# A change to a kernel

A Trainium2 kernel in Tile. Each change is traced through the code before it is run; then its result is given, and at the end why.

## The inputs

From the reference program:

~~~python
kernel_name = 'mk_conv_preact_d2_conv_nchw96_fb47f2'
~~~

The reference program's inputs, by name, type and shape:

~~~text
x: float32 [8, 96, 128, 128]
L0_conv_W_is: float32 [384, 96, 1, 3]
L0_conv_b_is: float32 [384]
L0_conv_W_ss: float32 [384, 96, 3]
L0_conv_b_ss: float32 [384]
L1_conv_dec_filters: float32 [384, 1, 6, 6]
L1_conv_rec_w: float32 [96, 4, 6, 6]
L1_conv_ln_w: float32 [96]
L1_conv_ln_b: float32 [96]
L1_conv_se_w1: float32 [18, 288]
L1_conv_se_b1: float32 [18]
L1_conv_se_w2: float32 [288, 18]
L1_conv_se_b2: float32 [288]
L1_conv_in_proj_w: float32 [384, 96]
L1_conv_conv_w: float32 [192, 1, 3, 3]
L1_conv_conv_b: float32 [192]
L1_conv_x_proj_w: float32 [4, 38, 192]
L1_conv_dt_w: float32 [4, 192, 6]
L1_conv_dt_b: float32 [4, 192]
L1_conv_A_logs: float32 [768, 16]
L1_conv_Ds: float32 [768]
L1_conv_out_norm_w: float32 [192]
L1_conv_out_norm_b: float32 [192]
L1_conv_out_proj_w: float32 [96, 192]
~~~

## The kernel

This version passes the check below. Parts that the changes do not touch are left out, as marked.

~~~python
from contextlib import ExitStack
import concourse.bass as bass
import concourse.tile as tile
from concourse import mybir
from concourse._compat import with_exitstack
F32 = mybir.dt.float32
AF = mybir.ActivationFunctionType
ALU = mybir.AluOpType
AX = mybir.AxisListType
PSUM = bass.MemoryType.PSUM
DRAM = bass.MemoryType.DRAM
B, C, H, W = 8, 96, 128, 128
H2, W2 = H // 2, W // 2
L = H2 * W2
DI = 192
NS = 16
NG = 3
RB = 4
NBLK = H // RB
RC = 32
RA = 8
HALF = 32
CH = 512
NCHK = L // CH
GN = 2
GN_EPS = 1e-5
LN_EPS = 1e-5
def group_norm_affine(nc, small, psum, gmat, eps, stats, scale, bias, tag):
    mv = small.tile([C, B, 2], F32, name=f"mv_{tag}")
    for b in range(B):
        nc.vector.bn_aggr(mv[:, b, :], stats[:, b, :, :].rearrange("p n s -> p (n s)"))
    mean = small.tile([C, B], F32, name=f"mean_{tag}")
    nc.vector.tensor_copy(mean, mv[:, :, 0])
    gm_ps = psum.tile([C, B], F32, name=f"gm_ps_{tag}", tag="gn_ps")
    nc.tensor.matmul(gm_ps, gmat, mean, start=True, stop=True)
    gm = small.tile([C, B], F32, name=f"gm_{tag}")
    nc.vector.tensor_copy(gm, gm_ps)
    d = small.tile([C, B], F32, name=f"d_{tag}")
# ... lines 39 to 41 left out
    gv_ps = psum.tile([C, B], F32, name=f"gv_ps_{tag}", tag="gn_ps")
    nc.tensor.matmul(gv_ps, gmat, d, start=True, stop=True)
    std = small.tile([C, B], F32, name=f"std_{tag}")
    nc.scalar.activation(std, gv_ps, AF.Sqrt, bias=eps[:C])
    nc.vector.reciprocal(scale, std)
    nc.vector.scalar_tensor_tensor(bias, gm, -1.0, scale, ALU.mult, ALU.mult)
@with_exitstack
def forward_kernel(ctx: ExitStack, tc: tile.TileContext, i, out):
    nc = tc.nc
    dram = ctx.enter_context(tc.tile_pool(name="dram", bufs=1, space=DRAM))
    x1_d = dram.tile([B, C, H, W], F32, name="x1_d")
    per_image = lambda name, shape: [dram.tile(shape, F32, name=f"{name}{b}") for b in range(B)]
    hi_d = per_image("hi_d", [NG, 96, L])
    ll_d = per_image("ll_d", [C, L])
    u_d = per_image("u_d", [2, DI, L])
    sz_d = per_image("sz_d", [DI, L])
    bc_d = per_image("bc_d", [4, 2 * NS, L])
    dt_d = per_image("dt_d", [128, L])
    yf_d = per_image("yf_d", [128, 3, L])
    y_d = per_image("y_d", [2, DI, L])
    const = ctx.enter_context(tc.tile_pool(name="const", bufs=1))
    def load(name, shape):
        t = const.tile(shape, F32, name=f"{name}_sb")
        nc.sync.dma_start(t, i[name])
        return t
    gmat = load("gmat", [C, C])
    rep = load("rep", [C, NG, 128])
    eps = const.tile([128, 1], F32, name="eps")
    nc.vector.memset(eps, GN_EPS)
    pooled = const.tile([96, NG, B], F32, name="pooled")
    attn = const.tile([128, NG, B], F32, name="attn")
    scr = const.tile([128, NG, B], F32, name="scr")
    bir = const.tile([128, NG, B], F32, name="bir")
    with ExitStack() as s:
        wp = s.enter_context(tc.tile_pool(name="l0w", bufs=1))
        blk = s.enter_context(tc.tile_pool(name="l0blk", bufs=2))
        gp = s.enter_context(tc.tile_pool(name="l0g", bufs=2))
        xsrc = i["x"].rearrange("b c h w -> c b h w")
        x1dst = x1_d.rearrange("b c h w -> c b h w")
        wq = wp.tile([128, 4, 3, 128], F32, name="wq")
        nc.vector.memset(wq, 0.0)
        def place(lanes, chunk, src):
            for m in range(3):
                nc.sync.dma_start(wq[lanes, chunk, m, 0:96], src[:, m, :])
                nc.sync.dma_start(wq[lanes, chunk, m, 96:128], src[:, 3, 32 * m:32 * m + 32])
        for tap in range(3):
            place(slice(0, 96), tap, i["wss"][:, tap])
        for tap in range(2):
            place(slice(96, 128), tap, i["wis"][0:32, tap])
            place(slice(64 * tap, 64 * tap + 64), 3, i["wis"][32:96, tap])
        for m in range(3):
            nc.vector.memset(wq[64:96, 3, m, 0:32], 0.0)
# ... lines 94 to 96 left out
        gb = wp.tile([128, 2, 3], F32, name="gb")
# ... lines 98 to 101 left out
        gbias = wp.tile([128, 3], F32, name="gbias")
        nc.vector.tensor_add(gbias, gb[:, 0, :], gb[:, 1, :])
        st0 = wp.tile([C, B, NBLK, 6], F32, name="st0")
        st1 = wp.tile([C, B, NBLK, 6], F32, name="st1")
        for k in range(NBLK):
            xb = blk.tile([128, B, RB * W], F32, name="xb")
# ... lines 108 to 110 left out
        sc0 = wp.tile([C, B], F32, name="sc0")
        bi0 = wp.tile([C, B], F32, name="bi0")
        with tc.tile_pool(name="gn0ps", bufs=2, space=PSUM) as ps:
            group_norm_affine(nc, wp, ps, gmat, eps, st0, sc0, bi0, "g0")
        scq = wp.tile([128, 2, B], F32, name="scq")
        biq = wp.tile([128, 2, B], F32, name="biq")
# ... lines 117 to 120 left out
        hx = [wp.tile([128, RB, B, W + 2], F32, name=f"hx{j}") for j in range(2)]
        x2 = [wp.tile([128, RB, B, W + 1], F32, name=f"x2{j}") for j in range(2)]
        for t in (*hx, *x2):
            nc.gpsimd.memset(t, 0.0)
        cst = wp.tile([C, B, W], F32, name="cst")
        nc.vector.memset(cst, 0.0)
        ps = s.enter_context(tc.tile_pool(name="l0ps", bufs=2, space=PSUM))
        for k in range(NBLK):
            rows = slice(k * RB, (k + 1) * RB)
            xb = blk.tile([128, B, RB * W], F32, name="xb")
            nc.sync.dma_start(xb[0:96], xsrc[:, :, rows, :])
            nc.sync.dma_start(xb[96:128], xsrc[0:32, :, rows, :])
            xs = blk.tile([128, B, RB * W], F32, name="xs")
# ... lines 134 to 143 left out
            x1b = blk.tile([C, B, RB * W], F32, name="x1b")
            for r in range(RB):
                hn = hk[:, r + 1] if r + 1 < RB else hx[(k + 1) % 2][:, 0]
                for hf in range(2):
                    bs = slice(4 * hf, 4 * hf + 4)
                    pg = [ps.tile([128, 4, W], F32, name=f"pg{m}") for m in range(3)]
# ... lines 150 to 155 left out
                    gt = [gp.tile([C, 4, W], F32, name=f"gate{m}") for m in range(3)]
                    gg = gp.tile([C, 4, W], F32, name="gate3")
# ... lines 158 to 166 left out
                    th = gp.tile([C, 4, W], F32, name="th")
                    nc.scalar.activation(th, cc, AF.Tanh)
                    hv = hn[0:96, bs, 1:W + 1]
                    nc.vector.tensor_mul(hv, o, th)
                    nc.gpsimd.tensor_add(x1b[:, bs, r * W:(r + 1) * W], xb[0:96, bs, r * W:(r + 1) * W], hv)
            for b in range(B):
                nc.vector.bn_stats(st1[:, b, k, :], x1b[:, b, :])
            nc.sync.dma_start(x1dst[:, :, rows, :], x1b)
        sc1 = wp.tile([C, B], F32, name="sc1")
        bi1 = wp.tile([C, B], F32, name="bi1")
        with tc.tile_pool(name="gn1ps", bufs=2, space=PSUM) as pn:
            group_norm_affine(nc, wp, pn, gmat, eps, st1, sc1, bi1, "g1")
            for g in range(NG):
                for src, dst in ((sc1, scr), (bi1, bir)):
                    pr = pn.tile([128, B], F32, name="pr", tag="gn_ps")
                    nc.tensor.matmul(pr, rep[:, g, :], src, start=True, stop=True)
                    nc.vector.tensor_copy(dst[:, g, :], pr)
    with ExitStack() as s:
        wp = s.enter_context(tc.tile_pool(name="bw", bufs=1))
        wd = wp.tile([128, 27, 128], F32, name="wd")
        winT = wp.tile([C + 1, 2 * DI], F32, name="winT")
        wc = wp.tile([C + 1, 9, DI], F32, name="wc")
        cen = wp.tile([C, C], F32, name="cen")
        nc.sync.dma_start(cen, i["ident"][0:C, 0:C])
        nc.vector.tensor_scalar_add(cen, cen, -1.0 / C)
        om = wp.tile([C, C], F32, name="om")
        nc.vector.memset(om, 1.0 / C)
        with tc.tile_pool(name="setup", bufs=1) as su, tc.tile_pool(name="setps", bufs=1, space=PSUM) as sps:
            eye4 = su.tile([128, 32], F32, name="eye4")
            nc.sync.dma_start(eye4, i["eye4"])
            wl = su.tile([128, 27 * 4], F32, name="wl")
            nc.sync.dma_start(wl, i["dec"])
            nc.vector.tensor_tensor(
                wd.rearrange("p t (f c) -> p (t f) c", c=32),
                wl.unsqueeze(2).to_broadcast([128, 27 * 4, 32]),
                eye4.unsqueeze(1).to_broadcast([128, 27 * 4, 32]), ALU.mult)
            lnw = su.tile([C, 2], F32, name="lnw")
            nc.sync.dma_start(lnw[:, 0:1], i["ln_w"])
            nc.sync.dma_start(lnw[:, 1:2], i["ln_b"])
            w0 = su.tile([C, 2 * DI], F32, name="w0")
            nc.sync.dma_start(w0, i["winT"])
            nc.vector.tensor_scalar_mul(winT[0:C], w0, lnw[:, 0:1])
            pb = sps.tile([1, 2 * DI], F32, name="pb")
            nc.tensor.matmul(pb, lnw[:, 1:2], w0, start=True, stop=True)
            rb = su.tile([1, 2 * DI], F32, name="rb")
            nc.vector.tensor_copy(rb, pb)
            nc.sync.dma_start(winT[C:C + 1, :], rb)
            cwb = su.tile([C + 1, 9, DI], F32, name="cwb")
            nc.sync.dma_start(cwb, i["conv_w"].unsqueeze(0).to_broadcast([C + 1, 9, DI]))
            nc.vector.tensor_tensor(wc, cwb, winT[:, 0:DI].unsqueeze(1).to_broadcast([C + 1, 9, DI]), ALU.mult)
            cb = su.tile([C + 1, DI], F32, name="cb")
            nc.sync.dma_start(cb[C:C + 1, :], i["conv_b"].rearrange("d o -> o d"))
            nc.vector.tensor_add(wc[C:C + 1, 4, :], wc[C:C + 1, 4, :], cb[C:C + 1, :])
        sg = s.enter_context(tc.tile_pool(name="bsg", bufs=10))
        io = s.enter_context(tc.tile_pool(name="bio", bufs=2))
        bcp = s.enter_context(tc.tile_pool(name="bbc", bufs=3))
        sp = s.enter_context(tc.tile_pool(name="bs", bufs=2))
        psh = s.enter_context(tc.tile_pool(name="bpsh", bufs=3, space=PSUM))
        psy = s.enter_context(tc.tile_pool(name="bpsy", bufs=1, space=PSUM))
        ps = s.enter_context(tc.tile_pool(name="bps", bufs=2, space=PSUM))
        stores = []
        def run(step):
            due = stores[:]
            stores.clear()
            step()
            for dst, src in due:
                nc.sync.dma_start(dst, src)
        def short(name):
            return sg.tile([128, 512], F32, name=name, tag="short")
        xw = wp.tile([128, 2, 2, 128], F32, name="xw")
        nc.vector.memset(xw, 0.0)
        for odr in range(2):
            bc0, dt0 = (0, 64) if odr == 0 else (64, 0)
            for kk in range(2):
                k = odr + 2 * kk
# ... lines 242 to 249 left out
        ident = wp.tile([128, 128], F32, name="ident")
        nc.sync.dma_start(ident, i["ident"])
        dtrow = [64, 0, 96, 32]
        dw = wp.tile([128, 2, 3, 128], F32, name="dw")
        nc.vector.memset(dw, 0.0)
        one = wp.tile([1, 1], F32, name="one")
        nc.vector.memset(one, 1.0)
        onecol = wp.tile([128, 1], F32, name="onecol")
        nc.vector.memset(onecol, 0.0)
        av = wp.tile([128, 2, 3, NS], F32, name="av")
        for k in range(4):
            r, p, h0 = dtrow[k], k // 2, k % 2
            nc.sync.dma_start(onecol[r + 6:r + 7, :], one)
            for q in range(3):
                ds = slice(64 * ((q + h0) % 3), 64 * ((q + h0) % 3) + 64)
                hs = slice(64 * h0, 64 * h0 + 64)
                nc.sync.dma_start(dw[r:r + 6, p, q, hs], i["dt_wT"][k, :, ds])
                nc.sync.dma_start(dw[r + 6:r + 7, p, q, hs], i["dt_b"][k, ds, :].rearrange("d o -> o d"))
                nc.sync.dma_start(av[hs, p, q, :], i["A_logs"][k, ds, :])
        nc.scalar.activation(av, av, AF.Exp)
        nc.vector.tensor_scalar_mul(av, av, -1.0)
        parts = ((0, 128), (128, 64))
        on = wp.tile([128, 128], F32, name="on")
        nc.vector.memset(on, 1.0 / DI)
        ceny = wp.tile([128, 2, DI], F32, name="ceny")
# ... lines 275 to 278 left out
        dsk = wp.tile([128, 2, 4], F32, name="dsk")
        dsum = wp.tile([128, 2], F32, name="dsum")
        onw = wp.tile([128, 2, 2], F32, name="onw")
        wo = wp.tile([128, 2, C], F32, name="wo")
        wow = wp.tile([128, 2, 2, C], F32, name="wow")
        for part_i, (d0, m) in enumerate(parts):
            nc.sync.dma_start(dsk[0:m, part_i, :], i["DsT"][d0:d0 + m, :])
            nc.vector.tensor_reduce(dsum[0:m, part_i:part_i + 1], dsk[0:m, part_i, :], AX.X, ALU.add)
            nc.sync.dma_start(onw[0:m, part_i, 0:1], i["out_norm_w"][d0:d0 + m, :])
            nc.sync.dma_start(onw[0:m, part_i, 1:2], i["out_norm_b"][d0:d0 + m, :])
            nc.sync.dma_start(wo[0:m, part_i, :], i["woutT"][d0:d0 + m, :])
            for j in range(2):
                nc.vector.tensor_scalar_mul(wow[0:m, part_i, j, :], wo[0:m, part_i, :],
                                            onw[0:m, part_i, j:j + 1])
        xp = wp.tile([C + 1, H2 + 2, W2 + 2], F32, name="xp")
        nc.vector.memset(xp, 0.0)
        nc.vector.memset(xp[C:C + 1, 1:H2 + 1, 1:W2 + 1], 1.0)
        turn_u = wp.tile([128, W2, HALF], F32, name="turn_u")
        turn_y = wp.tile([128, H2, HALF], F32, name="turn_y")
        turn_r = wp.tile([128, H2, HALF], F32, name="turn_r")
        tc.no_sync_barrier()
        nc.scalar.preload_act_table_set("natural_log_exp_and_others")
        tc.no_sync_barrier()
        def analysis(b):
            x1v = x1_d[b].rearrange("c (r two) w -> two c r w", two=2)
            part = io.tile([96, NG, L // 512], F32, name="part")
            def bands(j, g, lls):
                cs = slice(32 * g, 32 * g + 32)
                lo, hi = max(RA * j, 1), min(RA * j + RA + 1, H2)
                l0, l1 = lo - RA * j, hi + 1 - RA * j
                raw = io.tile([128, RA + 2, W], F32, name="raw")
                for q in range(4):
                    nc.sync.dma_start(raw[32 * q:32 * q + 32, l0:l1, :], x1v[q % 2, cs, lo - 1:hi, :])
                ph = io.tile([128, RA + 2, W2 + 2], F32, name="ph")
                for px in range(2):
                    p = slice(64 * px, 64 * px + 64)
                    nc.scalar.activation(ph[p, l0:l1, 1:W2 + 1], raw[p, l0:l1, px::2], AF.Identity,
                                         scale=scr[p, g, b:b + 1], bias=bir[p, g, b:b + 1])
                    a, z = (2, W2) if px == 0 else (1, W2 - 1)
                    nc.scalar.copy(ph[p, l0:l1, 0:1], ph[p, l0:l1, a:a + 1])
                    nc.scalar.copy(ph[p, l0:l1, W2 + 1:W2 + 2], ph[p, l0:l1, z:z + 1])
                for q in range(4):
                    p = slice(32 * q, 32 * q + 32)
                    if j == 0:
                        nc.scalar.copy(ph[p, 0, :], ph[p, 2 - q % 2, :])
                    if j == H2 // RA - 1:
                        nc.scalar.copy(ph[p, RA + 1, :], ph[p, RA - q % 2, :])
                pd = ps.tile([128, RA, W2], F32, name="pd", tag="mm")
                for tap in range(9):
                    ty, tx = divmod(tap, 3)
                    nc.tensor.matmul(pd, wd[:, 9 * g + tap, :], ph[:, ty:ty + RA, tx:tx + W2],
                                     start=(tap == 0), stop=(tap == 8))
                pdf = pd.rearrange("p r w -> p (r w)")
                his = short("his")
                nc.scalar.activation(his[0:96], pdf[0:96], AF.Copy, accum_out=part[:, g, j:j + 1])
                nc.scalar.copy(lls[cs], pdf[96:128])
                nc.scalar.dma_start(hi_d[b][g, :, 512 * j:512 * j + 512], his[0:96])
            def norm(j, lls):
                pm = ps.tile([C, 512], F32, name="pm", tag="mm")
# ... lines 338 to 342 left out
                pv = ps.tile([C, 512], F32, name="pv", tag="mm")
# ... lines 344 to 346 left out
                nc.vector.tensor_mul(xp[0:C, 1 + 8 * j:9 + 8 * j, 1:W2 + 1],
                                     xc[0:C].rearrange("p (r w) -> p r w", w=W2),
                                     pv.rearrange("p (r w) -> p r w", w=W2))
            def silu(dst, pre, m):
                e = short("e")
                nc.scalar.activation(e[0:m], pre, AF.Exp, scale=-1.0)
                nc.scalar.activation(e[0:m], e[0:m], AF.Ln, bias=1.0)
                nc.scalar.activation(e[0:m], e[0:m], AF.Exp, scale=-1.0)
                nc.vector.tensor_mul(dst[0:m], pre, e[0:m])
            us = {}
            def project(j, part_i):
                d0, m = parts[part_i]
                o = slice(512 * j, 512 * j + 512)
                pc = ps.tile([m, 8, W2], F32, name="pc", tag="mm")
# ... lines 361 to 370 left out
                pz = ps.tile([m, 8, W2], F32, name="pz", tag="mm")
# ... lines 372 to 376 left out
            def x_proj(odr, rhs, at):
                bp, dp = (slice(0, 64), slice(64, 128)) if odr == 0 else (slice(64, 128), slice(0, 64))
                px = ps.tile([128, 512], F32, name="px", tag="mm")
                for part_i, (d0, m) in enumerate(parts):
                    nc.tensor.matmul(px, xw[0:m, odr, part_i, :], rhs[part_i], start=(part_i == 0), stop=(part_i == 1))
                bcs = short("bcs")
                nc.scalar.copy(bcs[bp], px[bp])
                nc.scalar.activation(bcs[dp], px[dp], AF.Identity, bias=onecol[dp])
                for dst, src in ((bc_d[b][odr], bcs[bp.start:bp.start + 32]),
                                 (bc_d[b][odr + 2], bcs[bp.start + 32:bp.start + 64]),
                                 (dt_d[b][dp], bcs[dp])):
                    nc.scalar.dma_start(at(dst), src if odr == 0 else src.rearrange("p (w h) -> p w h", h=HALF))
            def rows_done(j):
                x_proj(0, [us[0], us[1][0:64]], lambda d: d[:, 512 * j:512 * j + 512])
            def columns(half, c):
                nw = 512 // HALF
                x_proj(1, [turn_u[:, nw * c:nw * c + nw, :].rearrange("p w h -> p (w h)"),
                           turn_r[0:64, nw * c:nw * c + nw, :].rearrange("p w h -> p (w h)")],
                       lambda d: d.rearrange("r (w h) -> r w h", h=H2)[:, nw * c:nw * c + nw, HALF * half:HALF * half + HALF])
            def turned(half):
                dst = u_d[b][1].rearrange("d (w h) -> d w h", h=H2)[:, :, HALF * half:HALF * half + HALF]
                nc.scalar.dma_start(dst[0:128], turn_u)
                nc.scalar.dma_start(dst[128:192], turn_r[0:64])
            def conv_block(j):
                yield lambda j=j: project(j, 0)
                yield lambda j=j: project(j, 1)
                yield lambda j=j: rows_done(j)
                if j % 4 == 3:
                    yield lambda j=j: turned(j // 4)
                    for c in range(4):
                        yield lambda j=j, c=c: columns(j // 4, c)
            for j in range(L // 512):
                box = []
                yield lambda box=box: box.append(short("lls"))
                for g in range(NG):
                    yield lambda j=j, g=g, box=box: bands(j, g, box[0])
                yield lambda j=j, box=box: norm(j, box[0])
                if j > 0:
                    yield from conv_block(j - 1)
            yield from conv_block(L // 512 - 1)
            yield lambda: nc.vector.tensor_reduce(pooled[:, :, b], part, AX.X, ALU.add)
        def output(b):
            def block(j):
                o = slice(512 * j, 512 * j + 512)
                yz, sq, zt = [], [], []
                for part_i, (d0, m) in enumerate(parts):
                    yr, yk, u, z = short("yr"), short("yk"), short("uo"), short("zo")
                    nc.sync.dma_start(yr[0:m], y_d[b][0, d0:d0 + m, o])
                    nc.sync.dma_start(yk[0:m], y_d[b][1, d0:d0 + m, o])
                    nc.sync.dma_start(u[0:m], u_d[b][0, d0:d0 + m, o])
                    nc.sync.dma_start(z[0:m], sz_d[b][d0:d0 + m, o])
                    nc.gpsimd.tensor_add(yr[0:m], yr[0:m], yk[0:m])
                    nc.vector.scalar_tensor_tensor(yr[0:m], u[0:m], dsum[0:m, part_i:part_i + 1], yr[0:m],
                                                   ALU.mult, ALU.add)
                    yz.append(yr), sq.append(yk), zt.append(z)
                for part_i, (d0, m) in enumerate(parts):
                    pf = ps.tile([m, 512], F32, name="pf", tag="mm")
                    for k_i, (_, k) in enumerate(parts):
                        nc.tensor.matmul(pf, ceny[0:k, k_i, d0:d0 + m], yz[k_i][0:k],
                                         start=(k_i == 0), stop=(k_i == 1))
                    nc.scalar.activation(sq[part_i][0:m], pf, AF.Square)
                    g = short("g")
                    nc.vector.tensor_mul(g[0:m], pf, zt[part_i][0:m])
                    yz.append(g)
                pv = ps.tile([C, 512], F32, name="pv", tag="mm")
                for part_i, (d0, m) in enumerate(parts):
                    nc.tensor.matmul(pv, on[0:m, 0:C], sq[part_i][0:m], start=(part_i == 0), stop=(part_i == 1))
                rs = short("rs")
                nc.scalar.activation(rs[0:C], pv, AF.Ln, bias=eps[:C])
                nc.scalar.activation(rs[0:C], rs[0:C], AF.Exp, scale=-0.5)
                po = ps.tile([C, 512], F32, name="po", tag="mm")
                for part_i, (d0, m) in enumerate(parts):
                    nc.tensor.matmul(po, wow[0:m, part_i, 0, :], yz[2 + part_i][0:m],
                                     start=(part_i == 0), stop=(part_i == 1))
                lo = short("lo")
                nc.vector.tensor_mul(lo[0:C], po, rs[0:C])
                pq = ps.tile([C, 512], F32, name="pq", tag="mm")
                for part_i, (d0, m) in enumerate(parts):
                    nc.tensor.matmul(pq, wow[0:m, part_i, 1, :], zt[part_i][0:m],
                                     start=(part_i == 0), stop=(part_i == 1))
                nc.vector.tensor_add(lo[0:C], pq, lo[0:C])
                stores.append((ll_d[b][:, o], lo[0:C]))
            for j in range(L // 512):
                yield lambda j=j: block(j)
        def delta(b, p, c):
            cs = slice(c * CH, (c + 1) * CH)
            dt = sp.tile([128, CH], F32, name="dt")
            nc.sync.dma_start(dt, dt_d[b][:, cs])
            du = sp.tile([128, 3, CH], F32, name="du")
# ... lines 466 to 468 left out
            dl = sp.tile([128, 3, CH], F32, name="dl")
            for q in range(3):
                pt = ps.tile([128, CH], F32, name="pt", tag="mm")
# ... lines 472 to 478 left out
        def scans(b, between):
            order = [(p, c) for p in range(2) for c in (range(NCHK) if p == 0 else reversed(range(NCHK)))]
            ready = [delta(b, *order[0])]
            for step, (p, c) in enumerate(order):
# ... lines 483 to 486 left out
                if first:
                    carry = sp.tile([128, 3, NS], F32, name="carry")
                py = [psy.tile([128, CH], F32, name=f"py{q}") for q in range(3)]
                if p == 1:
                    for q in range(3):
                        yf = sp.tile([128, CH], F32, name="yf")
                        nc.sync.dma_start(yf, yf_d[b][:, q, cs])
                        nc.tensor.matmul(py[q], ident, yf, start=True, stop=False)
                for n0 in range(0, NS, GN):
                    ns = slice(n0, n0 + GN)
                    bct = bcp.tile([128, 2 * GN, CH], F32, name="bct")
# ... lines 498 to 502 left out
                    for q in range(3):
                        xb = sp.tile([128, GN, CH], F32, name="xb", bufs=5)
                        nc.gpsimd.tensor_mul(xb, du[:, q, :].unsqueeze(1).to_broadcast([128, GN, CH]), bct[:, 0:GN])
                        xbs.append(xb)
                    for q in range(3):
# ... lines 508 to 510 left out
                        for j in range(GN):
                            da = psh.tile([128, CH], F32, name="da")
# ... lines 513 to 517 left out
                        if pool:
                            if not last:
                                nc.scalar.copy(carry[:, q, ns], xb[:, :, e])
                            hc = xb
                            nc.gpsimd.tensor_mul(hc, xb, bct[:, GN:2 * GN])
                        else:
                            hc = sp.tile([128, GN, CH], F32, name="hc")
                            for j in range(GN):
                                if not last:
                                    nc.scalar.copy(carry[:, q, n0 + j:n0 + j + 1], hv[j][:, e:e + 1])
                                nc.vector.tensor_mul(hc[:, j], hv[j], bct[:, GN + j])
                        for j in range(GN):
                            nc.tensor.matmul(py[q], ident, hc[:, j, :],
                                             start=(p == 0 and n0 + j == 0), stop=(n0 + j == NS - 1))
                    between()
                    if n0 == NS // 2 and step + 1 < len(order):
                        ready.append(delta(b, *order[step + 1]))
                for q in range(3):
                    y = sp.tile([128, CH], F32, name="y")
                    if p == 0:
                        nc.scalar.copy(y, py[q])
                        nc.scalar.dma_start(yf_d[b][:, q, cs], y)
                    else:
                        nc.scalar.copy(y[0:64], py[q][0:64])
                        nc.scalar.dma_start(y_d[b][0, 64 * q:64 * q + 64, cs], y[0:64])
                        turn = (turn_y[64:128], turn_r[64:128], turn_y[0:64])[q]
                        wl = CH // H2 * c % HALF
                        nc.scalar.copy(turn[:, :, wl:wl + CH // H2].rearrange("d h w -> d w h"),
                                       py[q][64:128].rearrange("p (w h) -> p w h", h=H2))
                if p == 1 and c % (NCHK // 2) == 0:
                    w0 = CH // H2 * c
                    dst = y_d[b][1].rearrange("d (h w) -> d h w", w=W2)[:, :, w0:w0 + HALF]
                    nc.scalar.dma_start(dst[0:128], turn_y)
                    nc.scalar.dma_start(dst[128:192], turn_r[64:128])
        for step in analysis(0):
            run(step)
        for b in range(B):
            todo = [*(output(b - 1) if b else ()), *(analysis(b + 1) if b + 1 < B else ())]
            slots, done = 2 * NCHK * NS // GN, [0, 0]
            def between():
                done[0] += 1
                while done[1] < len(todo) * done[0] // slots:
                    run(todo[done[1]])
                    done[1] += 1
            scans(b, between)
            for step in todo[done[1]:]:
                run(step)
        for step in output(B - 1):
            run(step)
        run(lambda: None)
    with ExitStack() as s:
        wp = s.enter_context(tc.tile_pool(name="cw", bufs=1))
        io = s.enter_context(tc.tile_pool(name="cio", bufs=2))
        ps = s.enter_context(tc.tile_pool(name="cps", bufs=4, space=PSUM))
        eye4 = wp.tile([128, 32], F32, name="eye4c")
        nc.sync.dma_start(eye4, i["eye4"])
        wl = wp.tile([128, 27 * 4], F32, name="wlc")
        nc.sync.dma_start(wl, i["rec"])
        wr = wp.tile([128, 27, 128], F32, name="wr")
        nc.vector.tensor_tensor(
            wr.rearrange("p t (f c) -> p (t f) c", c=32),
            wl.unsqueeze(2).to_broadcast([128, 27 * 4, 32]),
            eye4.unsqueeze(1).to_broadcast([128, 27 * 4, 32]), ALU.mult)
        w1 = wp.tile([96, NG, 18], F32, name="w1")
        nc.sync.dma_start(w1, i["se_w1"])
        b1 = wp.tile([18, 1], F32, name="b1")
        nc.sync.dma_start(b1, i["se_b1"])
        w2 = wp.tile([18, NG, 96], F32, name="w2")
        nc.sync.dma_start(w2, i["se_w2"])
        b2 = wp.tile([96, NG], F32, name="b2")
        nc.sync.dma_start(b2, i["se_b2"])
        nc.vector.memset(attn, 1.0)
        nc.vector.tensor_scalar_mul(pooled, pooled, 1.0 / L)
        p1 = ps.tile([18, B], F32, name="p1", tag="gn_ps", bufs=2)
        for g in range(NG):
            nc.tensor.matmul(p1, w1[:, g, :], pooled[:, g, :], start=(g == 0), stop=(g == NG - 1))
        hs = wp.tile([18, B], F32, name="hs")
        nc.scalar.activation(hs, p1, AF.Relu, bias=b1)
        for g in range(NG):
            p2 = ps.tile([96, B], F32, name="p2", tag="gn_ps", bufs=2)
            nc.tensor.matmul(p2, w2[:, g, :], hs, start=True, stop=True)
            nc.scalar.activation(attn[0:96, g, :], p2, AF.Sigmoid, bias=b2[:, g:g + 1])
        for b in range(B):
            x1v = x1_d[b].rearrange("c (r two) w -> two c r w", two=2)
            ov = out[b].rearrange("c (r two) w -> two c r w", two=2)
            for g in range(NG):
                cs = slice(32 * g, 32 * g + 32)
                for rc in range(H2 // RC):
                    lo, hi = max(rc * RC - 1, 0), min(rc * RC + RC + 1, H2)
                    l0, l1 = lo - rc * RC + 1, hi - rc * RC + 1
                    raw = io.tile([128, RC + 2, W2], F32, name="rawc")
                    nc.sync.dma_start(raw[0:96, l0:l1, :].rearrange("p r w -> p (r w)"),
                                      hi_d[b][g, :, lo * W2:hi * W2])
                    nc.sync.dma_start(raw[96:128, l0:l1, :].rearrange("p r w -> p (r w)"),
                                      ll_d[b][cs, lo * W2:hi * W2])
                    xr = io.tile([64, RC, W], F32, name="xr")
                    for py in range(2):
                        nc.sync.dma_start(xr[32 * py:32 * py + 32], x1v[py, cs, rc * RC:(rc + 1) * RC, :])
                    ph = io.tile([128, RC + 2, W2 + 2], F32, name="phc")
                    nc.gpsimd.memset(ph[:, :, 0:1], 0.0)
                    nc.gpsimd.memset(ph[:, :, W2 + 1:W2 + 2], 0.0)
                    if rc == 0:
                        nc.gpsimd.memset(ph[:, 0, :], 0.0)
                    if rc == H2 // RC - 1:
                        nc.gpsimd.memset(ph[:, RC + 1, :], 0.0)
                    nc.scalar.activation(ph[:, l0:l1, 1:W2 + 1], raw[:, l0:l1, :], AF.Copy,
                                         scale=attn[:, g, b:b + 1])
                    for n in range(RC // 8):
                        pd = ps.tile([128, 8, W2], F32, name="pdc")
                        for tap in range(9):
                            ty, tx = divmod(tap, 3)
                            nc.tensor.matmul(pd, wr[:, 9 * g + tap, :],
                                             ph[:, 8 * n + ty:8 * n + ty + 8, tx:tx + W2],
                                             start=(tap == 0), stop=(tap == 8))
                        for px in range(2):
                            v = xr[:, 8 * n:8 * n + 8, px::2]
                            nc.vector.tensor_add(v, v, pd[64 * px:64 * px + 64])
                    for py in range(2):
                        nc.scalar.dma_start(ov[py, cs, rc * RC:(rc + 1) * RC, :], xr[32 * py:32 * py + 32])
def _layouts(inp):
    import numpy as np
    a = {k: np.asarray(v) for k, v in inp.items()}
    p = {k[8:]: v for k, v in a.items() if k.startswith("L1_conv_")}
    forder = [1, 2, 3, 0]
    lay = {"x": a["x"]}
    lay["wis"] = a["L0_conv_W_is"][:, :, 0, :2].reshape(3, 4, 32, C, 2).transpose(3, 4, 1, 0, 2).reshape(C, 2, 4, C)
    lay["wss"] = a["L0_conv_W_ss"].reshape(3, 4, 32, C, 3).transpose(3, 4, 1, 0, 2).reshape(C, 3, 4, C)
    lay["b_is"] = a["L0_conv_b_is"].reshape(3, 4, 32).transpose(0, 2, 1).reshape(C, 4)
    lay["b_ss"] = a["L0_conv_b_ss"].reshape(3, 4, 32).transpose(0, 2, 1).reshape(C, 4)
    lay["dec"] = (p["dec_filters"].reshape(NG, 32, 4, 3, 2, 3, 2)[:, :, forder]
                  .transpose(6, 4, 1, 0, 3, 5, 2).reshape(128, 27 * 4))
    lay["rec"] = (p["rec_w"].reshape(NG, 32, 4, 3, 2, 3, 2)[:, :, forder][:, :, :, :, ::-1, :, ::-1]
                  .transpose(2, 1, 0, 3, 5, 6, 4).reshape(128, 27 * 4))
    lay["ln_w"] = p["ln_w"].reshape(C, 1)
    lay["ln_b"] = p["ln_b"].reshape(C, 1)
    lay["se_w1"] = p["se_w1"].reshape(18, NG, 32, 3).transpose(3, 2, 1, 0).reshape(96, NG, 18)
    lay["se_b1"] = p["se_b1"].reshape(18, 1)
    lay["se_w2"] = p["se_w2"].reshape(NG, 32, 3, 18).transpose(3, 0, 2, 1).reshape(18, NG, 96)
    lay["se_b2"] = p["se_b2"].reshape(NG, 32, 3).transpose(2, 1, 0).reshape(96, NG)
    lay["winT"] = p["in_proj_w"].T
    lay["conv_w"] = p["conv_w"].reshape(DI, 9).T
    lay["conv_b"] = p["conv_b"].reshape(DI, 1)
    lay["xprojT"] = p["x_proj_w"].transpose(2, 0, 1)
    lay["dt_wT"] = p["dt_w"].transpose(0, 2, 1)
    lay["dt_b"] = p["dt_b"].reshape(4, DI, 1)
    lay["A_logs"] = p["A_logs"].reshape(4, DI, NS)
    lay["DsT"] = p["Ds"].reshape(4, DI).T
    lay["out_norm_w"] = p["out_norm_w"].reshape(DI, 1)
    lay["out_norm_b"] = p["out_norm_b"].reshape(DI, 1)
    lay["woutT"] = p["out_proj_w"].T
    f = np.float32
    lay["gmat"] = np.kron(np.eye(C // 3), np.full((3, 3), 1.0 / 3.0)).astype(f)
    rep = np.zeros((C, NG, 128), f)
    for g in range(NG):
        for q in range(128):
            rep[32 * g + q % 32, g, q] = 1.0
    lay["rep"] = rep
    lay["eye4"] = np.tile(np.eye(32, dtype=f), (4, 1))
    lay["ident"] = np.eye(128, dtype=f)
    lay["fold"] = np.tile(np.eye(64, dtype=f), (2, 1))
    return {k: np.ascontiguousarray(v) for k, v in lay.items()}
def kernel(**inputs):
    import concourse.bacc as bacc
    from concourse.bass_utils import run_bass_kernel_spmd
    arrays = _layouts(inputs)
    nc = bacc.Bacc("TRN2", target_bir_lowering=False, num_devices=1)
    aps = {k: nc.dram_tensor(f"in_{k}", v.shape, mybir.dt.from_np(v.dtype), kind="ExternalInput").ap()
           for k, v in arrays.items()}
    out = nc.dram_tensor("out_0", (B, C, H, W), F32, kind="ExternalOutput").ap()
    with tile.TileContext(nc) as tc:
        forward_kernel(tc, aps, out)
    r = run_bass_kernel_spmd(nc, [{f"in_{k}": v for k, v in arrays.items()}], core_ids=[0])
    return r.results[0]["out_0"]
~~~

## The check

Each version is built for the chip and then run in the instruction-level simulator with its race detector on. The run must end, and the outputs must be finite and agree with the reference within bounds. A version can fail by a data race, a semaphore race, a deadlock, NaN or inf, wrong values, a read of memory that it has not written, or a refusal by the build. The simulator fills memory that was never written with NaN and refuses most reads of bytes that still belong to an earlier tile. Tile gives a tile its slot at its first write; tiles of one tag take their slots in the order in which the code first writes them, while other ready work may be reordered; a deadlock over slots is found when the kernel is built.

## Change 1, to the kernel above

~~~diff
--- before.py
+++ after.py
@@ -17,7 +17,6 @@
 NG = 3
 RB = 4
 NBLK = H // RB
-RC = 32
 RA = 8
 HALF = 32
 CH = 512
@@ -49,6 +48,7 @@
 def forward_kernel(ctx: ExitStack, tc: tile.TileContext, i, out):
     nc = tc.nc
     dram = ctx.enter_context(tc.tile_pool(name="dram", bufs=1, space=DRAM))
+    wr_d = dram.tile([128, 27 * 128], F32, name="wr_d")
     x1_d = dram.tile([B, C, H, W], F32, name="x1_d")
     per_image = lambda name, shape: [dram.tile(shape, F32, name=f"{name}{b}") for b in range(B)]
     hi_d = per_image("hi_d", [NG, 96, L])
@@ -60,15 +60,8 @@
     yf_d = per_image("yf_d", [128, 3, L])
     y_d = per_image("y_d", [2, DI, L])
     const = ctx.enter_context(tc.tile_pool(name="const", bufs=1))
-    def load(name, shape):
-        t = const.tile(shape, F32, name=f"{name}_sb")
-        nc.sync.dma_start(t, i[name])
-        return t
-    gmat = load("gmat", [C, C])
-    rep = load("rep", [C, NG, 128])
     eps = const.tile([128, 1], F32, name="eps")
     nc.vector.memset(eps, GN_EPS)
-    pooled = const.tile([96, NG, B], F32, name="pooled")
     attn = const.tile([128, NG, B], F32, name="attn")
     scr = const.tile([128, NG, B], F32, name="scr")
     bir = const.tile([128, NG, B], F32, name="bir")
@@ -76,6 +69,10 @@
         wp = s.enter_context(tc.tile_pool(name="l0w", bufs=1))
         blk = s.enter_context(tc.tile_pool(name="l0blk", bufs=2))
         gp = s.enter_context(tc.tile_pool(name="l0g", bufs=2))
+        gmat = wp.tile([C, C], F32, name="gmat")
+        nc.sync.dma_start(gmat, i["gmat"])
+        rep = wp.tile([C, NG, 128], F32, name="rep")
+        nc.sync.dma_start(rep, i["rep"])
         xsrc = i["x"].rearrange("b c h w -> c b h w")
         x1dst = x1_d.rearrange("b c h w -> c b h w")
         wq = wp.tile([128, 4, 3, 128], F32, name="wq")
@@ -200,6 +197,14 @@
                 wd.rearrange("p t (f c) -> p (t f) c", c=32),
                 wl.unsqueeze(2).to_broadcast([128, 27 * 4, 32]),
                 eye4.unsqueeze(1).to_broadcast([128, 27 * 4, 32]), ALU.mult)
+            wl2 = su.tile([128, 27 * 4], F32, name="wl2")
+            nc.sync.dma_start(wl2, i["rec"])
+            wr = su.tile([128, 27, 128], F32, name="wr")
+            nc.vector.tensor_tensor(
+                wr.rearrange("p t (f c) -> p (t f) c", c=32),
+                wl2.unsqueeze(2).to_broadcast([128, 27 * 4, 32]),
+                eye4.unsqueeze(1).to_broadcast([128, 27 * 4, 32]), ALU.mult)
+            nc.sync.dma_start(wr_d, wr.rearrange("p t c -> p (t c)"))
             lnw = su.tile([C, 2], F32, name="lnw")
             nc.sync.dma_start(lnw[:, 0:1], i["ln_w"])
             nc.sync.dma_start(lnw[:, 1:2], i["ln_b"])
@@ -217,7 +222,7 @@
             cb = su.tile([C + 1, DI], F32, name="cb")
             nc.sync.dma_start(cb[C:C + 1, :], i["conv_b"].rearrange("d o -> o d"))
             nc.vector.tensor_add(wc[C:C + 1, 4, :], wc[C:C + 1, 4, :], cb[C:C + 1, :])
-        sg = s.enter_context(tc.tile_pool(name="bsg", bufs=10))
+        sg = s.enter_context(tc.tile_pool(name="bsg", bufs=9))
         io = s.enter_context(tc.tile_pool(name="bio", bufs=2))
         bcp = s.enter_context(tc.tile_pool(name="bbc", bufs=3))
         sp = s.enter_context(tc.tile_pool(name="bs", bufs=2))
@@ -290,6 +295,19 @@
             for j in range(2):
                 nc.vector.tensor_scalar_mul(wow[0:m, part_i, j, :], wo[0:m, part_i, :],
                                             onw[0:m, part_i, j:j + 1])
+        w1 = wp.tile([96, NG, 18], F32, name="w1")
+        nc.sync.dma_start(w1, i["se_w1"])
+        nc.vector.tensor_scalar_mul(w1, w1, 1.0 / L)
+        b1 = wp.tile([18, 1], F32, name="b1")
+        nc.sync.dma_start(b1, i["se_b1"])
+        w2 = wp.tile([18, NG, 96], F32, name="w2")
+        nc.sync.dma_start(w2, i["se_w2"])
+        b2n = wp.tile([96, NG], F32, name="b2n")
+        nc.sync.dma_start(b2n, i["se_b2"])
+        nc.vector.tensor_scalar_mul(b2n, b2n, -1.0)
+        nc.vector.memset(attn, 1.0)
+        zero = wp.tile([128, W2 + 2], F32, name="zero")
+        nc.vector.memset(zero, 0.0)
         xp = wp.tile([C + 1, H2 + 2, W2 + 2], F32, name="xp")
         nc.vector.memset(xp, 0.0)
         nc.vector.memset(xp[C:C + 1, 1:H2 + 1, 1:W2 + 1], 1.0)
@@ -414,7 +432,62 @@
                 if j > 0:
                     yield from conv_block(j - 1)
             yield from conv_block(L // 512 - 1)
-            yield lambda: nc.vector.tensor_reduce(pooled[:, :, b], part, AX.X, ALU.add)
+            def attention():
+                pooled = io.tile([96, NG], F32, name="pooled")
+                nc.vector.tensor_reduce(pooled, part, AX.X, ALU.add)
+                p1 = ps.tile([18, 1], F32, name="p1", tag="mm")
+                for g in range(NG):
+                    nc.tensor.matmul(p1, w1[:, g, :], pooled[:, g:g + 1], start=(g == 0), stop=(g == NG - 1))
+                hs = io.tile([18, 1], F32, name="hs")
+                nc.scalar.activation(hs, p1, AF.Relu, bias=b1)
+                for g in range(NG):
+                    p2 = ps.tile([96, 1], F32, name="p2", tag="mm")
+                    nc.tensor.matmul(p2, w2[:, g, :], hs, start=True, stop=True)
+                    at = attn[0:96, g, b:b + 1]
+                    nc.scalar.activation(at, p2, AF.Exp, scale=-1.0, bias=b2n[:, g:g + 1])
+                    nc.scalar.activation(at, at, AF.Ln, bias=1.0)
+                    nc.scalar.activation(at, at, AF.Exp, scale=-1.0)
+            yield attention
+        def synthesis(b):
+            x1v = x1_d[b].rearrange("c (r two) w -> two c r w", two=2)
+            ov = out[b].rearrange("c (r two) w -> two c r w", two=2)
+            wg = [None]
+            def weights(g):
+                wg[0] = io.tile([128, 9, 128], F32, name="wg")
+                nc.sync.dma_start(wg[0].rearrange("p t c -> p (t c)"), wr_d[:, 9 * 128 * g:9 * 128 * g + 9 * 128])
+                for t in range(0, 9, 3):
+                    nc.scalar.activation(wg[0][:, t:t + 3], wg[0][:, t:t + 3], AF.Copy, scale=attn[:, g, b:b + 1])
+            def block(g, j):
+                cs = slice(32 * g, 32 * g + 32)
+                rows = slice(RA * j, RA * j + RA)
+                lo, hi = max(RA * j - 1, 0), min(RA * j + RA + 1, H2)
+                l0, l1 = lo - RA * j + 1, hi - RA * j + 1
+                ph = io.tile([128, RA + 2, W2 + 2], F32, name="ph")
+                for src, p in ((hi_d[b][g], slice(0, 96)), (ll_d[b][cs], slice(96, 128))):
+                    nc.sync.dma_start(ph[p, l0:l1, 1:W2 + 1],
+                                      src[:, lo * W2:hi * W2].rearrange("c (r w) -> c r w", w=W2))
+                nc.scalar.copy(ph[:, :, ::W2 + 1], zero[:, 0:2 * RA + 4].rearrange("p (r w) -> p r w", w=2))
+                if j == 0:
+                    nc.scalar.copy(ph[:, 0, :], zero)
+                if j == H2 // RA - 1:
+                    nc.scalar.copy(ph[:, RA + 1, :], zero)
+                xr = io.tile([128, RA + 2, W], F32, name="raw")[0:64, 0:RA]
+                for py in range(2):
+                    nc.sync.dma_start(xr[32 * py:32 * py + 32], x1v[py, cs, rows, :])
+                pd = ps.tile([128, RA, W2], F32, name="pd", tag="mm")
+                for tap in range(9):
+                    ty, tx = divmod(tap, 3)
+                    nc.tensor.matmul(pd, wg[0][:, tap, :], ph[:, ty:ty + RA, tx:tx + W2],
+                                     start=(tap == 0), stop=(tap == 8))
+                for px in range(2):
+                    v = xr[:, :, px::2]
+                    nc.vector.tensor_add(v, v, pd[64 * px:64 * px + 64])
+                for py in range(2):
+                    stores.append((ov[py, cs, rows, :], xr[32 * py:32 * py + 32]))
+            for g in range(NG):
+                yield lambda g=g: weights(g)
+                for j in range(H2 // RA):
+                    yield lambda g=g, j=j: block(g, j)
         def output(b):
             def block(j):
                 o = slice(512 * j, 512 * j + 512)
@@ -552,7 +625,7 @@
         for step in analysis(0):
             run(step)
         for b in range(B):
-            todo = [*(output(b - 1) if b else ()), *(analysis(b + 1) if b + 1 < B else ())]
+            todo = [*((*output(b - 1), *synthesis(b - 1)) if b else ()), *(analysis(b + 1) if b + 1 < B else ())]
             slots, done = 2 * NCHK * NS // GN, [0, 0]
             def between():
                 done[0] += 1
@@ -562,78 +635,9 @@
             scans(b, between)
             for step in todo[done[1]:]:
                 run(step)
-        for step in output(B - 1):
+        for step in (*output(B - 1), *synthesis(B - 1)):
             run(step)
         run(lambda: None)
-    with ExitStack() as s:
-        wp = s.enter_context(tc.tile_pool(name="cw", bufs=1))
-        io = s.enter_context(tc.tile_pool(name="cio", bufs=2))
-        ps = s.enter_context(tc.tile_pool(name="cps", bufs=4, space=PSUM))
-        eye4 = wp.tile([128, 32], F32, name="eye4c")
-        nc.sync.dma_start(eye4, i["eye4"])
-        wl = wp.tile([128, 27 * 4], F32, name="wlc")
-        nc.sync.dma_start(wl, i["rec"])
-        wr = wp.tile([128, 27, 128], F32, name="wr")
-        nc.vector.tensor_tensor(
-            wr.rearrange("p t (f c) -> p (t f) c", c=32),
-            wl.unsqueeze(2).to_broadcast([128, 27 * 4, 32]),
-            eye4.unsqueeze(1).to_broadcast([128, 27 * 4, 32]), ALU.mult)
-        w1 = wp.tile([96, NG, 18], F32, name="w1")
-        nc.sync.dma_start(w1, i["se_w1"])
-        b1 = wp.tile([18, 1], F32, name="b1")
-        nc.sync.dma_start(b1, i["se_b1"])
-        w2 = wp.tile([18, NG, 96], F32, name="w2")
-        nc.sync.dma_start(w2, i["se_w2"])
-        b2 = wp.tile([96, NG], F32, name="b2")
-        nc.sync.dma_start(b2, i["se_b2"])
-        nc.vector.memset(attn, 1.0)
-        nc.vector.tensor_scalar_mul(pooled, pooled, 1.0 / L)
-        p1 = ps.tile([18, B], F32, name="p1", tag="gn_ps", bufs=2)
-        for g in range(NG):
-            nc.tensor.matmul(p1, w1[:, g, :], pooled[:, g, :], start=(g == 0), stop=(g == NG - 1))
-        hs = wp.tile([18, B], F32, name="hs")
-        nc.scalar.activation(hs, p1, AF.Relu, bias=b1)
-        for g in range(NG):
-            p2 = ps.tile([96, B], F32, name="p2", tag="gn_ps", bufs=2)
-            nc.tensor.matmul(p2, w2[:, g, :], hs, start=True, stop=True)
-            nc.scalar.activation(attn[0:96, g, :], p2, AF.Sigmoid, bias=b2[:, g:g + 1])
-        for b in range(B):
-            x1v = x1_d[b].rearrange("c (r two) w -> two c r w", two=2)
-            ov = out[b].rearrange("c (r two) w -> two c r w", two=2)
-            for g in range(NG):
-                cs = slice(32 * g, 32 * g + 32)
-                for rc in range(H2 // RC):
-                    lo, hi = max(rc * RC - 1, 0), min(rc * RC + RC + 1, H2)
-                    l0, l1 = lo - rc * RC + 1, hi - rc * RC + 1
-                    raw = io.tile([128, RC + 2, W2], F32, name="rawc")
-                    nc.sync.dma_start(raw[0:96, l0:l1, :].rearrange("p r w -> p (r w)"),
-                                      hi_d[b][g, :, lo * W2:hi * W2])
-                    nc.sync.dma_start(raw[96:128, l0:l1, :].rearrange("p r w -> p (r w)"),
-                                      ll_d[b][cs, lo * W2:hi * W2])
-                    xr = io.tile([64, RC, W], F32, name="xr")
-                    for py in range(2):
-                        nc.sync.dma_start(xr[32 * py:32 * py + 32], x1v[py, cs, rc * RC:(rc + 1) * RC, :])
-                    ph = io.tile([128, RC + 2, W2 + 2], F32, name="phc")
-                    nc.gpsimd.memset(ph[:, :, 0:1], 0.0)
-                    nc.gpsimd.memset(ph[:, :, W2 + 1:W2 + 2], 0.0)
-                    if rc == 0:
-                        nc.gpsimd.memset(ph[:, 0, :], 0.0)
-                    if rc == H2 // RC - 1:
-                        nc.gpsimd.memset(ph[:, RC + 1, :], 0.0)
-                    nc.scalar.activation(ph[:, l0:l1, 1:W2 + 1], raw[:, l0:l1, :], AF.Copy,
-                                         scale=attn[:, g, b:b + 1])
-                    for n in range(RC // 8):
-                        pd = ps.tile([128, 8, W2], F32, name="pdc")
-                        for tap in range(9):
-                            ty, tx = divmod(tap, 3)
-                            nc.tensor.matmul(pd, wr[:, 9 * g + tap, :],
-                                             ph[:, 8 * n + ty:8 * n + ty + 8, tx:tx + W2],
-                                             start=(tap == 0), stop=(tap == 8))
-                        for px in range(2):
-                            v = xr[:, 8 * n:8 * n + 8, px::2]
-                            nc.vector.tensor_add(v, v, pd[64 * px:64 * px + 64])
-                    for py in range(2):
-                        nc.scalar.dma_start(ov[py, cs, rc * RC:(rc + 1) * RC, :], xr[32 * py:32 * py + 32])
 def _layouts(inp):
     import numpy as np
     a = {k: np.asarray(v) for k, v in inp.items()}
~~~

### Trace

1. Hunks in order.
 - `RC` removed.
 - `wr_d` is a new DRAM tile, `[128, 3456]`.
 - `load` and the const tiles `gmat`, `rep`, `pooled` go. `gmat` and `rep` move into `l0w`.
 - Setup pool: `wl2`, `wr`, and a store of `wr` to `wr_d`.
 - `bsg` goes from 10 to 9 slots (tag `short`).
 - `bw` gains `w1`, `b1`, `w2`, `b2n`, `zero`; `attn` is memset there.
 - `analysis` ends in `attention`, with tiles `pooled`, `hs` and PSUM tag `mm`.
 - New `synthesis`: tags `wg`, `ph`, `raw`, `mm`, and deferred `stores`.
 - `todo` and the tail append `synthesis`. The last phase is removed.

2. Names. Do `gmat` or `rep` have readers outside the first stack? The printed readers are both `group_norm_affine` calls and `matmul(pr, rep[:, g, :], ...)`, all inside that `with`, after their DMAs. `RC` was read only in the removed phase. Lines 94 to 96 and 98 to 101 are unseen; no printed line calls `load` after the change.

3. SBUF total in the middle phase, bytes per partition.
 - `bw`: wd 13824, winT 1536, wc 6912, cen and om 768, xw 2048, ident 512, dw 3072, av 384, on 512, ceny 1536, wo 768, wow 1536, xp 17424, three turns 24576, small tiles about 70: 75478.
 - New in `bw`: w1 216, w2 1152, zero 264, b1 and b2n 16: 1648.
 - `bsg`: 9 × 2048 = 18432.
 - `bio`: 2 × (part 96 + raw 5120 + ph 2640 + wg 4608) = 24928, plus pooled and hs 32.
 - `bbc`: 3 × 8192 = 24576.
 - `bs`: dt 4096, du 12288, dl 12288, carry 384, yf 4096, xb 20480, hc 8192, y 4096: 65920.
 - const: 292.
 
 The sum is about 211306. The Trainium skill's SBUF page gives about 208 KiB usable, 212992. The margin is about 1.6 KiB, and rounding small tiles to 32 bytes takes a few hundred bytes of it. An unseen tile in `scans`, `delta` or `norm` could break this. The visible uses suggest none: where `pool` holds, `tensor_mul(hc, xb, ...)` finds the state in `xb`, and the three-slot PSUM tile `da` can hold it otherwise. The total fits on what is printed, and it is the tightest count in the change.

4. Does `xr = io.tile([128, RA + 2, W], F32, name="raw")[0:64, 0:RA]` open a new tag? The kernel names its tiles through `name`, as in `py{q}`, so this shares `raw` with identical shape. `ph` also matches at [128, 10, 66]. No extra space comes from either.

5. Setup pool: `wr` adds 13824 and `wl2` 432, before `bsg`, `bio` and `bs` open, so there is ample room. `wr_d` is stored from `wr.rearrange("p t c -> p (t c)")`, 27·128 = 3456 columns. `weights(g)` reads columns 1152g to 1152g+1152; for g=2 the end is 3456. The write comes earlier in program order and on a Tile DRAM tile, so the read waits for it.

6. `short` with 9 slots: can `output` block up? Deferred stores matter: `run` executes the step and only then issues the previous step's stores. In block j, `lo` of block j-1 is still held. The first eight tiles (yr, yk, uo, zo twice) make 9 live, exactly the slots. `uo` of both parts dies at `scalar_tensor_tensor`. At the first `g`, live are lo_prev, yr×2, yk×2, zo×2 = 7, plus g = 8. At the second `g` the count is 9, even with both yr held. After the `pv` matmuls yk×2 is gone, yr×2 too, so live are lo_prev, zo×2, g×2, and `rs`, `lo` make 7. The store of lo_prev then issues before block j+1. Nine suffice without any reordering.

7. `short` in `analysis`: `bands` holds lls and his. `conv_block(j-1)` follows `norm(j)`, whose lls is finished. `project` is partly unseen; its visible demand is us, a result and `e` per part plus pending stores from the step before, about 7. Nothing printed exceeds 9.

8. `raw` with 2 slots under deferred stores. block(0,0) takes slot A and appends its stores. block(0,1) takes B, then A's stores issue. block(0,2) reuses A after them. At a group change `weights` runs and flushes. At the end of `synthesis(b-1)` the next step is `box.append(short("lls"))`, which writes nothing and then flushes, so `bands` finds both slots releasable. At the very end `run(lambda: None)` flushes. No cycle forms.

9. Are `ll_d` stores emitted before their readers? output block 7 appends its store; it issues after the next step, `weights(0)`. `block(0, 0)` reads rows 0 to 8 only after that. Had `weights` been absent, the first block would still not have needed rows 56 up. The write precedes every overlapping read in program order.

10. Edges of `ph` in `synthesis`. j=0: lo=0, hi=9, l0=1, l1=10; row 0 is zeroed. j=3: lo=23, hi=33, l0=0, l1=10. j=7: lo=55, hi=64, l0=0, l1=9; row 9 is zeroed. Columns `::W2 + 1` of 66 are 0 and 65, shape [128, 10, 2], and `zero[:, 0:20]` matches. All 660 elements are written before the nine taps read them.

11. Values. Scaling weight rows by `attn[:, g, b:b+1]` equals scaling `ph` partitions, since both are the contraction axis. Rows 96 to 127 keep 1.0 from the memset. Each `weights` reloads fresh bytes, so scaling is not compounded. Three slices 0:3, 3:6, 6:9 cover the taps.

12. `attention`: `w1` carries 1/L. exp(-x - b2), ln(1 + e), exp(-·) is the sigmoid. Relu is filler in every set by the Trainium skill's ScalarE page, so the preloaded exp/ln set serves. Shapes: [96,18] with [96,1], then [18,96] with [18,1]. Each matmul output is in its own `mm` bank; PSUM is 3+3+2 = 8 banks as before. `p1` completes its group before `p2` opens.

13. Is `attn` column b ready for `synthesis(b)`? `analysis(b)` completes before iteration b, and `synthesis(b)` runs in iteration b+1. Lambdas bind g and j; `b` and `part` are generator locals. `wg[0]` is rebound only when the steps run in order, and two `wg` slots cover groups g and g+1.

14. Engine legality: `tensor_add(v, v, pd[64 * px:...])` has one PSUM input. The new border copies are ScalarE on SBUF. No GpSimd op touches PSUM. The removed GpSimd memsets guarded only the removed tiles.

15. Forecast: no failure follows from a printed line. The riskiest new access is the `short` pool at nine live tiles, closed by the `uo` release at `scalar_tensor_tensor` before the first `g`. The second risk is the SBUF total of about 211.3 KB against 213.0 KB, where a refusal could come only from an unseen tile. A pass is expected.

Verdict before the run: it passes the check (chance of passing: 84 in 100).

### Result

The version passed the check. It also gave the right result on a Trainium2 chip.

## Why change 1 passed

A near version was refused by the build:

~~~text
ValueError: Not enough space for pool "bs" with 64.375 kb per partition, max_allocated=0 in MemoryType.SB. There was 63.65625 kb per partition left
  Pool allocated at kernel.py:230
  line 694, in kernel: forward_kernel(tc, aps, out)
~~~

From that version to this one:

~~~diff
--- before.py
+++ after.py
@@ -61,10 +61,4 @@
     y_d = per_image("y_d", [2, DI, L])
     const = ctx.enter_context(tc.tile_pool(name="const", bufs=1))
-    def load(name, shape):
-        t = const.tile(shape, F32, name=f"{name}_sb")
-        nc.sync.dma_start(t, i[name])
-        return t
-    gmat = load("gmat", [C, C])
-    rep = load("rep", [C, NG, 128])
     eps = const.tile([128, 1], F32, name="eps")
     nc.vector.memset(eps, GN_EPS)
@@ -76,4 +70,8 @@
         blk = s.enter_context(tc.tile_pool(name="l0blk", bufs=2))
         gp = s.enter_context(tc.tile_pool(name="l0g", bufs=2))
+        gmat = wp.tile([C, C], F32, name="gmat")
+        nc.sync.dma_start(gmat, i["gmat"])
+        rep = wp.tile([C, NG, 128], F32, name="rep")
+        nc.sync.dma_start(rep, i["rep"])
         xsrc = i["x"].rearrange("b c h w -> c b h w")
         x1dst = x1_d.rearrange("b c h w -> c b h w")
~~~

The tightest place is SBUF when `sp = s.enter_context(tc.tile_pool(name="bs", bufs=2))` opens. The change puts `wg`, `w1`, `w2` and `zero` beside the scan buffers, so every byte of `const` counts there.

The message gives the rule: a pool must fit in what is left per partition. `bs` needs 64.375 kb = 65920 bytes; the near version had 63.65625 kb = 65184, so it was 736 short. Its lines `gmat = load("gmat", [C, C])` and `rep = load("rep", [C, NG, 128])` put 384 + 1536 = 1920 bytes in `const`, which stays open throughout.

This version writes `gmat = wp.tile([C, C], F32, name="gmat")` and `rep = wp.tile([C, NG, 128], F32, name="rep")` in the `l0w` pool, which closes with the first stack. Their printed readers, `group_norm_affine` and `matmul(pr, rep[:, g, :], ...)`, all lie there. That leaves 67104 bytes for 65920, a computed margin of 1184.

The skill's SBUF page gives about 208 KiB usable, which agrees with the message.

The trace in hindsight. The forecast was right. Step 3 decided it: its `bs` sum of 65920 bytes equals the message's 64.375 kb, and its total recounts to 211306. Its raw margin less the 1184 from the message leaves a few hundred bytes for rounding small tiles, in line with its "a few hundred bytes".

Step 2 checked the move of `gmat` and `rep` only for names, without tying its 1920 bytes to the margin. Step 15 put the `short` pool ahead of space, although space is where the near version broke.

Steps 3 and 7 rested partly on left-out lines of `scans`, `delta`, `norm` and `project`. The pass settles the doubts about unseen tiles in `bs` and about nine `short` slots.

To carry over. When a change merges a phase into one whose SBUF is nearly full, sum every pool open at the last allocation in bytes, and check whether tiles in a kernel-long pool are read only in an earlier, closed phase.
